# A change to a kernel

A Trainium2 kernel in raw Bass. Each change is traced through the code before it is run; then its result is given, and at the end why.

## The inputs

From the reference program:

~~~python
kernel_name = 'mk_prb_d2_jaxref_r4_60d1b3'
~~~

The reference program's inputs, by name, type and shape:

~~~text
L0_attn_x: float32 [2, 2048, 256]
L0_attn_W_z: float32 [256, 256]
L0_attn_W_params: float32 [96, 256]
L0_attn_conv_w: float32 [256, 1, 4]
L0_attn_W_dt: float32 [256, 64]
L0_attn_b_dt: float32 [256]
L0_attn_A_log: float32 [256, 16]
L0_attn_D: float32 [256]
L0_attn_W_out: float32 [256, 256]
L0_ffn_controller: float32 [256, 16, 4]
L0_ffn_f1: float32 [256, 16, 4, 64]
L0_ffn_f2: float32 [16, 4, 64, 256]
L0_ffn_bias: float32 [16, 4, 64]
L1_attn_fw_Win: float32 [256, 1024]
L1_attn_fw_convw: float32 [512, 4]
L1_attn_fw_convb: float32 [512]
L1_attn_fw_Wx: float32 [512, 48]
L1_attn_fw_Wdt: float32 [16, 512]
L1_attn_fw_bdt: float32 [512]
L1_attn_fw_Alog: float32 [512, 16]
L1_attn_fw_D: float32 [512]
L1_attn_fw_Wout: float32 [512, 256]
L1_attn_bw_Win: float32 [256, 1024]
L1_attn_bw_convw: float32 [512, 4]
L1_attn_bw_convb: float32 [512]
L1_attn_bw_Wx: float32 [512, 48]
L1_attn_bw_Wdt: float32 [16, 512]
L1_attn_bw_bdt: float32 [512]
L1_attn_bw_Alog: float32 [512, 16]
L1_attn_bw_D: float32 [512]
L1_attn_bw_Wout: float32 [512, 256]
L1_attn_fwn_w: float32 [256]
L1_attn_fwn_b: float32 [256]
L1_attn_fin_w: float32 [256]
L1_attn_fin_b: float32 [256]
L1_attn_ff_W1: float32 [256, 512]
L1_attn_ff_b1: float32 [512]
L1_attn_ff_W2: float32 [512, 256]
L1_attn_ff_b2: float32 [256]
L1_ffn_W_exp: float32 [256, 1024]
L1_ffn_b_exp: float32 [1024]
L1_ffn_up_weights: float32 [10, 512, 2, 2]
L1_ffn_up_bias: float32 [1024]
L1_ffn_down_weights: float32 [10, 512, 2, 2]
L1_ffn_W_con: float32 [1024, 256]
L1_ffn_b_con: float32 [256]
L1_ffn_down_bias: float32 [256]
~~~

## The kernel

This version passes the check below. Parts that the changes do not touch are left out, as marked.

~~~python
from contextlib import ExitStack
import concourse.bass as bass
from concourse import mybir
ALU = mybir.AluOpType
ACT = mybir.ActivationFunctionType
F32 = mybir.dt.float32
BF16 = mybir.dt.bfloat16
AX = mybir.AxisListType
P = 128
E = 256
C = E // P
B = 2
L = 2048
T = B * L
TT = 512
TC = 1024
NS = 16
KC = 4
PAD = KC - 1
LP = L + 2 * PAD
GROUPS = 4
UNITS = GROUPS * NS
CREDIT = 2
EPS = 1e-5
ds = bass.ds
class Mem:
# ... lines 27 to 29 left out
    def sb(self, name, shape, dt=F32):
        return self.ctx.enter_context(self.nc.sbuf_tensor(f"{self.tag}_{name}", shape, dt))
    def ps(self, name, shape, dt=F32):
        return self.ctx.enter_context(self.nc.psum_tensor(f"{self.tag}_{name}", shape, dt))
    def sem(self, name):
        Mem.used.append(self.nc.alloc_semaphore(name=f"{self.tag}_{name}"))
# ... lines 36 to 40 left out
def constants(nc, k):
    with ExitStack() as ctx:
# ... lines 43 to 46 left out
        def _(dve):
            dve.memset(k.mean[:], 1.0 / E)
            dve.memset(k.xn[:, :, :, 0:PAD], 0.0)
            dve.memset(k.xn[:, :, :, PAD + L:LP], 0.0).then_inc(zeroed, 1)
# ... lines 51 to 56 left out
def selectors(pool, k, built):
    pool.memset(k.sel[:], 0.0).then_inc(built, 1)
    for part in range(3):
        pool.wait_ge(built, 1 + part)
        pool.affine_select(out=k.sel[:], in_=k.sel[:], compare_op=ALU.not_equal, fill=1.0, base=-32 * part,
                           pattern=[[-1, NS], [0, P]], channel_multiplier=1).then_inc(built, 1)
def layernorm(nc, k, src, load=None, save=None, before=None):
    with ExitStack() as ctx:
# ... lines 65 to 73 left out
        logged, newton, normed, saved = m.sem("logged"), m.sem("newton"), m.sem("normed"), m.sem("saved")
# ... lines 75 to 78 left out
        def over_batches(engine, body):
            if before is None:
                with engine.Fori(0, B) as b:
                    body(b)
            else:
                for b in range(B):
# ... lines 85 to 96 left out
        def _(sp):
            if load is not None:
                def body(b):
                    for q in range(PB):
                        sp.wait_ge(centred, b * (q + 2) + 1)
                        sp.dma_start(src[:, :, ds(b * L + q * TT, TT)],
                                     load.rearrange("(c p) t -> p c t", p=P)[:, :, ds(b * L + q * TT, TT)]
# ... lines 104 to 111 left out
        def _(pool):
            pool.sem_inc(normed, 2)
            def body(b):
                for q in range(PB):
                    i = b * PB + q
                    if save is not None:
                        pool.wait_ge(before.added, 2 + (i + 1))
                        pool.dma_start(save.rearrange("(c p) t -> p c t", p=P)[:, :, ds(b * L + q * TT, TT)],
                                       src[:, :, ds(b * L + q * TT, TT)]).then_inc(saved, 16)
                    pool.wait_ge(newton, 4 + 2 * i + 2)
                    for c in range(C):
                        xs = k.xn[:, c, b, ds(PAD + q * TT, TT)]
                        ins = pool.tensor_tensor(xs, xs, rstd[:, q % 2, :], ALU.mult)
                    ins.then_inc(normed, 1)
            over_batches(pool, body)
            if save is not None:
                pool.wait_ge(saved, 16 * B * PB)
        @block.tensor
        def _(pe):
            if before is not None:
                pe.sem_inc(before.out_ready, 2)
# ... lines 133 to 135 left out
            def body(b):
                def means(q):
# ... lines 138 to 140 left out
                    if before is not None:
                        pe.wait_ge(before.added, 2 + (i + 1))
                    pe.wait_ge(centred, i + 1)
                    for c in range(C):
                        mm = pe.matmul(stat[:, q % 2, :], half_mean[:], src[:, c, ds(b * L + q * TT, TT)],
# ... lines 146 to 157 left out
        def _(act):
            act.preload_act_table_set("natural_log_exp_and_others")
# ... lines 160 to 162 left out
            def body(b):
                def squares(q):
# ... lines 165 to 167 left out
                    act.activation(sq[:, q % 2], k.xn[:, :, b, ds(PAD + q * TT, TT)], ACT.Square,
                                   scale=2.0).then_inc(squared, 1)
                def roots(q):
# ... lines 171 to 173 left out
                    act.activation(logv[:, q % 2, :], var[:, q % 2, :], ACT.Ln, bias=epst[:, 0:1]).then_inc(logged, 1)
# ... lines 175 to 181 left out
        def _(dve):
            dve.memset(epst[:], EPS)
            dve.memset(half_mean[:], 0.5 / E).then_inc(set_up, 1)
            if before is not None:
                dve.sem_inc(before.added, 2)
            dve.sem_inc(centred, 2)
            dve.sem_inc(newton, 4)
            def body(b):
                def centre(q):
                    i = b * PB + q
                    dve.wait_ge(mean_ready, i + 1)
                    for c in range(C):
                        ins = dve.scalar_tensor_tensor(
                            out=k.xn[:, c, b, ds(PAD + q * TT, TT)], in0=src[:, c, ds(b * L + q * TT, TT)], scalar=-0.5,
                            in1=stat[:, q % 2, :], op0=ALU.mult, op1=ALU.add)
                    ins.then_inc(centred, 1)
                def correct(q):
# ... lines 199 to 201 left out
                    dve.scalar_tensor_tensor(out=ra[:, j, :], in0=var[:, j, :], scalar=EPS, in1=r2[:, j, :], op0=ALU.add,
                                             op1=ALU.mult).then_inc(newton, 1)
                    dve.wait_ge(newton, 4 + 2 * i + 1)
                    dve.wait_ge(normed, 1 + i)
                    dve.scalar_tensor_tensor(out=rstd[:, j, :], in0=ra[:, j, :], scalar=-3.0, in1=r0[:, j, :],
                                             op0=ALU.add, op1=ALU.mult).then_inc(newton, 1)
                staggered(centre, correct, before and (lambda q: before.add(dve, b * PB + q, q % 2)))
            over_batches(dve, body)
def scan_counts(it, g):
    return it * UNITS + g * NS
class ScanRing:
    def __init__(self, m):
        banks = m.ps("banks", [P, 8, TT])
        self.banks = banks
# ... lines 216 to 218 left out
        self.drive = m.sb("drive", [P, 3, TC])
        self.h = m.sb("h", [P, 3, TC])
        self.prod = m.sb("prod", [P, 2, TC])
# ... lines 222 to 226 left out
        self.sum_done = m.sem("sum_done")
def flat(ap):
    return ap.rearrange("p a t -> p (a t)")
def dve_credits(dve, r):
    dve.sem_inc(r.scan_done, CREDIT)
def split_rows(dve, step, i, rows, parts, half, mid, rest):
    dve.tensor_copy(parts[0:32, :], rows).then_inc(step, 1)
    dve.wait_ge(step, i * 5 + 1)
    dve.tensor_tensor(rest, rows, parts[0:32, :], ALU.subtract).then_inc(step, 1)
# ... lines 236 to 239 left out
    dve.tensor_tensor(rest, rest, mid, ALU.subtract).then_inc(step, 1)
    dve.wait_ge(step, i * 5 + 4)
    dve.tensor_copy(parts[64:96, :], rest).then_inc(step, 1)
def mixer0(nc, k, acc):
    R = 64
    G = GROUPS
    a = k.a
    H2 = L // TC
# ... lines 248 to 254 left out
    ALL_POOL, ALL_DVE = by_pool(UNITS), by_dve(UNITS)
    c0_rows = nc.dram_tensor("c0_rows", (B * NS, L), F32, kind="Internal").ap()
    blocks = [(c, hf) for c in range(C) for hf in range(H2)]
    with ExitStack() as ctx:
        m = Mem(nc, ctx, "mix0")
        wz, wout = m.sb("wz", [P, C, E]), m.sb("wout", [P, C, E])
        wpar = m.sb("wpar", [P, C, P])
        wdt = m.sb("wdt", [P, E])
        taps, bdt, alog, dcol = m.sb("taps", [P, C, KC]), m.sb("bdt", [P, C]), m.sb("alog", [P, C, NS]), m.sb("dcol", [P, C])
        ea, neg_a, mask, keep = (m.sb(n, [P, C * NS]) for n in ("ea", "neg_a", "mask", "keep"))
# ... lines 265 to 272 stand in the diff
        rows, dtin = shared[0:32, :], shared[64:64 + R, :]
        c_row, diag = m.sb("c_row", [P, TC]), m.sb("diag", [P, 2, P])
        parts = m.sb("parts", [96, L], BF16)
        state = m.sb("state", [P, C * (NS + 1)])
        zs = m.sb("zs", [P, C, L])
        r = ScanRing(m)
        banks = r.banks
        flatb = banks[:].rearrange("p a t -> p (a t)")
        decay = [flat(banks[:, 0:2, :]), flat(banks[:, 2:4, :])]
        y_bank = banks[:, 6:8, :]
# ... lines 283 to 302 stand in the diff
        @block.sync
        def _(sp):
            sp.wait_ge(cleared, 1)
            for dst, src in (
# ... lines 307 to 311 left out
                (taps[:], a["conv_w"].rearrange("(c p) k -> p c k", p=P)),
                (bdt[:], a["b_dt"]),
                (alog[:], a["A_log"].rearrange("(c p) n -> p c n", p=P)),
                (dcol[:], a["D"]),
# ... lines 316 to 322 stand in the diff
                sp.sem_inc(rows_kept, 1)
                for i in range(UNITS):
                    if pooled(i):
                        hf = blocks[i // NS][1]
                        sp.wait_ge(pooled_ready, b * ALL_POOL + (1 + by_pool(i)))
                        sp.dma_start(c_row[:], c0_rows[ds(b * NS + i % NS, 1), hf * TC:(hf + 1) * TC].broadcast_to((P, TC))
                                     ).then_inc(row_loaded, 16)
        @block.gpsimd
# ... lines 331 to 344 stand in the diff
                    pool.wait_ge(mask_ready, b * UNITS + (i + 1))
                    pool.tensor_tensor(r.drive[:, i % 3, :], r.drive[:, i % 3, :], part(du, i // NS),
                                       ALU.add).then_inc(r.drive_ready, 1)
                def products(i):
                    pool.wait_ge(r.scan_done, CREDIT + b * UNITS + (i + 1))
                    pool.wait_ge(row_loaded, b * (16 * ALL_POOL) + 16 * (by_pool(i) + 1))
                    pool.wait_ge(r.sum_done, CREDIT + b * UNITS + (i - 1))
                    pool.tensor_tensor(r.prod[:, i % 2, :], r.h[:, i % 3, :], c_row[:], ALU.mult).then_inc(pooled_ready, 1)
                drives(0)
                for i in range(UNITS):
                    if i + 1 < UNITS:
# ... lines 356 to 359 left out
        def _(act):
            act.preload_act_table_set("natural_log_exp_and_others")
            act.wait_ge(loaded, LOADS)
            act.activation(ea[:], alog[:].rearrange("p c n -> p (c n)"), ACT.Exp).then_inc(ea_ready, 1)
# ... lines 364 to 373 stand in the diff
                act.wait_ge(rows_kept, b + 1)
                act.activation(dtin, flatb[64:128, 0:L], ACT.Copy).then_inc(par_kept, 1)
                act.activation(rows, flatb[0:32, 0:L], ACT.Copy).then_inc(par_kept, 1)
                for c in range(C):
# ... lines 378 to 404 stand in the diff
                    act.activation(r.drive[:, i % 3, :], part(dd, i // NS), ACT.Copy,
                                   scale=mask[:, at:at + 1]).then_inc(mask_ready, 1)
                def decays(i):
                    c = blocks[i // NS][0]
                    at = c * NS + i % NS
                    act.activation(decay[i % 2], part(dt, i // NS), ACT.Exp, scale=neg_a[:, at:at + 1]).then_inc(r.decay_ready, 1)
                def save_state(i):
# ... lines 412 to 415 left out
                    act.wait_ge(r.scan_done, CREDIT + b * UNITS + (i + 1))
                    act.activation(state[:, at:at + 1], r.h[:, i % 3, TC - 1:TC], ACT.Copy).then_inc(saved, 1)
                def diagonal(i):
                    at = blocks[i // NS][0] * NS + i % NS
# ... lines 420 to 427 stand in the diff
                        masked(i + 1)
                    if i:
                        save_state(i - 1)
                    if pooled(i):
                        diagonal(i)
        @block.vector
        def _(dve):
            dve.memset(wpar[:], 0.0).then_inc(cleared, 1)
            dve.memset(one[:], 1.0)
            dve.sem_inc(added, 3)
# ... lines 438 to 440 left out
            dve.tensor_scalar(neg_a[:], ea[:], -1.0, None, ALU.mult).then_inc(setup, 1)
            dve.tensor_scalar(mask[:], ea[:], 1e-5, None, ALU.is_lt).then_inc(setup, 1)
            dve.wait_ge(setup, 2)
            dve.tensor_scalar(keep[:], mask[:], -1.0, 1.0, ALU.mult, ALU.add).then_inc(setup, 1)
            dve.tensor_scalar(den[:], neg_a[:], 1e-10, None, ALU.add).then_inc(setup, 1)
            dve.wait_ge(setup, 4)
            dve.tensor_tensor(den[:], den[:], mask[:], ALU.subtract).then_inc(setup, 1)
            dve.wait_ge(setup, 5)
            dve.reciprocal(rec[:], den[:]).then_inc(setup, 1)
            dve.wait_ge(setup, 6)
            dve.tensor_tensor(rsum[:], rec[:], keep[:], ALU.mult).then_inc(setup, 1)
            dve.wait_ge(setup, 7)
# ... lines 453 to 459 stand in the diff
                        if t == 1:
                            dve.wait_ge(tap0, b * C + (c + 1))
                        else:
# ... lines 463 to 498 stand in the diff
                        dve.wait_ge(rs_ready, b * G + (g + 1))
# ... lines 500 to 514 stand in the diff
                    dve.wait_ge(r.decay_ready, b * UNITS + (i + 1))
                    dve.wait_ge(r.drive_ready, b * UNITS + (i + 1))
                    if i >= 3:
                        if pooled(i - 3):
                            dve.wait_ge(pooled_ready, b * ALL_POOL + (1 + by_pool(i - 2)))
                        else:
                            dve.wait_ge(r.prod_ready, b * ALL_DVE + by_dve(i - 2))
                        if not blocks[(i - 3) // NS][1]:
                            dve.wait_ge(saved, b * (C * NS) + (blocks[(i - 3) // NS][0] * NS + (i - 3) % NS + 1))
                    if hf:
                        dve.wait_ge(saved, b * (C * NS) + (c * NS + i % NS + 1))
                    dve.tensor_tensor_scan(r.h[:, i % 3, :], decay[i % 2], r.drive[:, i % 3, :], state[:, at:at + 1],
                                           ALU.mult, ALU.add).then_inc(r.scan_done, 1)
                def products(i):
                    at = blocks[i // NS][0] * NS + i % NS
                    dve.wait_ge(r.scan_done, CREDIT + b * UNITS + (i + 1))
                    dve.wait_ge(r.chat_ready, b * ALL_DVE + by_dve(i + 1))
                    dve.wait_ge(r.sum_done, CREDIT + b * UNITS + i - 1 if i else CREDIT + b * UNITS)
                    dve.scalar_tensor_tensor(out=r.prod[:, i % 2, :], in0=r.h[:, i % 3, :], scalar=reff[:, at:at + 1],
                                             in1=flat(r.chat), op0=ALU.mult, op1=ALU.mult).then_inc(r.prod_ready, 1)
                def gate_y(g):
                    yg = part(u, g, 1)
                    dve.wait_ge(r.sum_done, CREDIT + scan_counts(b, g) + NS)
                    dve.tensor_tensor(yg, flat(y_bank), yg, ALU.subtract).then_inc(y_step, 1)
                    dve.wait_ge(y_step, b * G + (g + 1))
                    dve.wait_ge(gate_ready, b * G + (g + 1))
                    dve.tensor_tensor(yg, yg, part(zs, g), ALU.mult).then_inc(gated, 1)
                scans(0)
                for i in range(UNITS):
                    if i + 1 < UNITS:
                        scans(i + 1)
                    if not pooled(i):
                        products(i)
# ... lines 548 to 558 stand in the diff
            pe.sem_inc(out_ready, 1)
            pe.wait_ge(loaded, LOADS)
            pe.wait_ge(setup, SETUP)
            for c in range(C):
# ... lines 563 to 578 stand in the diff
                    for q in range(2):
                        mm = pe.matmul(banks[:, dt_bank[g % 2] + q, :], wdt[64:64 + R, c * P:(c + 1) * P],
                                       dtin[:, hf * TC + q * TT:hf * TC + (q + 1) * TT], start=True, stop=True)
                    mm.then_inc(dt_ready, 1)
                def row_sums(g):
                    c, hf = blocks[g]
                    for q in range(2):
                        o = hf * TC + q * TT
# ... lines 587 to 598 stand in the diff
                    else:
                        pe.wait_ge(gate_ready, b * G + (g - 1))
                    for q in range(2):
                        for kk in range(C):
                            mm = pe.matmul(banks[:, z_bank[g] + q, :], wz[:, kk, c * P:(c + 1) * P],
# ... lines 604 to 609 stand in the diff
                def spread_c(i):
                    hf = blocks[i // NS][1]
                    for q in range(2):
                        o = hf * TC + q * TT
                        mm = pe.matmul(r.chat[:, q, :], k.sel[:, i % NS, :], parts[:, o:o + TT], start=True, stop=True)
                    mm.then_inc(r.chat_ready, 1)
                def add(i):
                    which = diag[:, by_pool(i) % 2, :] if pooled(i) else k.ident[:]
                    for q in range(2):
                        mm = pe.matmul(y_bank[:, q, :], which, r.prod[:, i % 2, q * TT:(q + 1) * TT],
                                       start=i % NS == 0, stop=True, skip_group_check=True)
                    mm.then_inc(r.sum_done, 1)
                spread_c(0)
                for i in range(UNITS):
# ... lines 624 to 626 left out
                    else:
                        pe.wait_ge(r.prod_ready, b * ALL_DVE + by_dve(i + 1))
                        after = i + 1 + pooled(i + 1)
                        if after < UNITS:
                            spread_c(after)
                    if i % NS == 0 and i:
                        pe.wait_ge(gated, b * G + i // NS)
                    add(i)
                pe.wait_ge(gated, b * G + 3)
                for n in range(G):
                    hf, c = n // C, n % C
                    if n == 2:
                        pe.wait_ge(gated, b * G + G)
                    for q in range(2):
                        o = 1 + hf * TC + q * TT
# ... lines 642 to 644 left out
                    mm.then_inc(out_ready, 1)
def experts0(nc, k, acc):
    GS, SL, F = 16, 64, 64
    NG = L // GS
    QG = TT // GS
    NQ = L // TT
# ... lines 651 to 654 left out
    z = nc.dram_tensor("slot_outputs", (B, NG, SL, E), F32, kind="Internal").ap()
    with ExitStack() as keep:
        perm_t = Mem(nc, keep, "exp").sb("perm_t", [P, T])
        with ExitStack() as ctx:
            m = Mem(nc, ctx, "exa")
            ctrl, bias = m.sb("ctrl", [P, C, P]), m.sb("bias", [P, SL // 2])
# ... lines 661 to 671 left out
            banks = m.ps("banks", [P, 8, TT])
# ... lines 673 to 681 left out
            def _(sp):
                ctl = a["controller"].rearrange("(c p) m -> p c m", p=P)
                for dst, src in ((ctrl[:, :, 0:SL], ctl), (ctrl[:, :, SL:P], ctl), (bias[:], a["bias"]),
# ... lines 685 to 688 left out
                for n in range(B * NE):
# ... lines 690 to 697 left out
            def _(pool):
                for n in range(B * NE):
# ... lines 700 to 705 left out
                for r in range(KEPT):
                    pool.wait_ge(stored[r], 16 * (2 * B * NE // KEPT))
# ... lines 708 to 712 left out
            def _(act):
# ... lines 714 to 716 left out
                def keep_tokens(i):
# ... lines 718 to 722 left out
                    act.activation(work[:, i % 2, :], flat(banks[:, 1:3, :]), ACT.Copy).then_inc(xtok_ready, 1)
                def keep_selected(i, hh):
# ... lines 725 to 727 left out
                    for v in (0, 1):
                        for c in range(C):
                            to, of = selected(i, hh, v, c)
                            ins = act.activation(to, of, ACT.Copy)
                    ins.then_inc(act_sel, 1)
# ... lines 733 to 740 left out
                for b in range(B):
# ... lines 742 to 749 left out
            def _(dve):
# ... lines 751 to 756 left out
                def choose(i):
                    lg = banks[:, 0, :].rearrange("p (g t) -> p g t", t=GS)
# ... lines 759 to 762 left out
                    dve.tensor_tensor(ltg, lg, tie[:], ALU.add).then_inc(pstep, 1)
# ... lines 764 to 772 left out
                    dve.tensor_tensor(pq[:].rearrange("p (g t) -> p g t", t=GS), ltg, parity[:],
                                      ALU.mult).then_inc(perm_ready, 1)
# ... lines 775 to 779 left out
                def keep_selected(i, hh):
# ... lines 781 to 783 left out
                    for v in (2, 3):
                        for c in range(C):
                            to, of = selected(i, hh, v, c)
                            ins = dve.tensor_copy(to, of)
                    ins.then_inc(dve_sel, 1)
                def relu(n):
# ... lines 790 to 794 left out
                    dve.tensor_tensor(inner[:, j], hidden[j].rearrange("p (s g) -> p s g", g=P),
                                      bias[:, at:at + EG // 2].unsqueeze(2).broadcast_to([P, EG // 2, P]),
# ... lines 797 to 821 left out
            def _(pe):
# ... lines 823 to 832 left out
                def turn(i):
# ... lines 834 to 911 left out
        layernorm(nc, k, acc, save=k.x1, before=Combine(acc, perm_t, z, k.ident[:]))
class Combine:
    def __init__(self, acc, perm_t, z, ident):
        self.acc, self.perm_t, self.z, self.ident = acc, perm_t, z, ident
    def place(self, m):
# ... lines 917 to 921 left out
        (self.tok_ready, self.tok_kept, self.out_ready, self.added) = (m.sem(n) for n in (
            "tok_ready tok_kept out_ready added").split())
    def load(self, sp, i, i2, j):
        zr = self.z.rearrange("b (q r h) s d -> (h s) (b q) r d", h=2, r=TT // 32)
        sp.wait_ge(self.tok_ready, 8 + i * 4 - 4)
        sp.dma_start(self.zp[:, j], zr[:, ds(i, 1)].rearrange("p q r d -> p (q r) d")).then_inc(self.z_loaded[j], 16)
    def products(self, pe, i, i2, j):
        pe.wait_ge(self.z_loaded[j], i2 * 16 + 16)
        def turned(q):
            pe.wait_ge(self.tok_kept, 2 + i * 4 + (q + 1))
            if q == 0:
                pe.wait_ge(self.added, i + 2)
# ... lines 934 to 944 left out
        turned(3).then_inc(self.out_ready, 1)
    def keep(self, act, i, j):
        for q in range(4):
            act.wait_ge(self.tok_ready, 8 + i * 4 + (q + 1))
            act.wait_ge(self.out_ready, 2 + i - 1)
            act.activation(self.tok[:, j, q, :], self.by_token[:, q % 2, 0:E], ACT.Copy).then_inc(self.tok_kept, 1)
    def add(self, dve, i, j):
        dve.wait_ge(self.out_ready, 2 + (i + 1))
        ac = self.acc[:, :, ds(i * TT, TT)]
        dve.tensor_tensor(ac, self.out[:], ac, ALU.add).then_inc(self.added, 1)
# ... lines 955 to 981 left out
def mixer1(nc, k):
# ... lines 983 to 987 left out
    SLOTS, HR = 4, 3
# ... lines 989 to 1014 left out
    with ExitStack() as ctx:
# ... lines 1016 to 1023 left out
        one, eps, zero = m.sb("one", [P, 1]), m.sb("eps", [P, 1]), m.sb("zero", [P, PAD])
# ... lines 1025 to 1032 left out
        side_in, prod = m.sb("side_in", [P, 3, TC]), m.sb("prod", [P, 2, TC])
        h = m.sb("h", [P, HR, TC])
        x = m.sb("x", [P, 2, PAD + TC])
        lin, ex = (m.sb(n, [P, TC])[:] for n in ("lin", "ex"))
# ... lines 1037 to 1040 left out
        banks = m.ps("banks", [P, 8, TT])
        drive = [flat(banks[:, 2:4, :]), flat(banks[:, 4:6, :])]
        y_bank = banks[:, 6:8, :]
        (loaded, cleared, ea_ready, setup, averaged, in_loaded, wdt_loaded, wz_loaded, wout_loaded, wout_ready,
# ... lines 1045 to 1047 left out
         exp_done, one_more, log_done, soft_step, soft_done, dtu_ready) = (m.sem(n) for n in (
# ... lines 1049 to 1067 left out
        def _(sp):
# ... lines 1069 to 1095 left out
            def load_yf(p, hf):
                if not way(p):
                    return
                if p + 1 < NP and hf == 0:
                    sp.wait_ge(soft_done, (p + 2) * MB)
# ... lines 1101 to 1160 left out
        def _(pool):
            def times_u(p, g, hf):
                pool.wait_ge(soft_done, p * MB + g + 1)
                pool.wait_ge(u_ready, p * MB + g + 1)
                ins = pool.tensor_tensor(half(dtu[:, g, :], hf), half(dt[:, g, :], hf), half(u[:, p % 2, g, :], hf), ALU.mult)
                if hf:
                    ins.then_inc(dtu_ready, 1)
            def product(un):
# ... lines 1169 to 1171 left out
                if un >= 2:
                    pool.wait_ge(sum_done, un - 1)
                pool.tensor_tensor(prod[:, un % 2, :], spread[:, i % SLOTS, :], h[:, un % HR, :],
                                   ALU.mult).then_inc(prod_ready, 1)
            def drives(un, hf):
# ... lines 1177 to 1182 left out
                ins = pool.tensor_tensor(half(side_in[:, 2, :], hf), half(spread[:, i % SLOTS, :], hf),
                                         half(dtu[:, g % MB, :], hf), ALU.mult)
                if hf:
                    ins.then_inc(pooled_ready, 1)
# ... lines 1187 to 1203 left out
        def _(act):
# ... lines 1205 to 1211 left out
            def decays(un):
# ... lines 1213 to 1215 left out
                if at % NS == 0:
                    act.wait_ge(soft_done, p * MB + at // NS + 1)
# ... lines 1218 to 1245 left out
            def skip(p, g):
                if p or g:
                    act.wait_ge(gated, p * MB + g)
                else:
                    act.wait_ge(y_opened, 1)
                act.activation(flat(y_bank), u[:, p % 2, g, :], ACT.Copy, scale=small[:, way(p), 2, g:g + 1]).then_inc(skip_done, 1)
            def silu_u(p, g):
                act.wait_ge(tap_done, p * 12 + 3 * (g + 1))
                act.activation(u[:, p % 2, g, :], u[:, p % 2, g, :], ACT.Silu).then_inc(u_ready, 1)
            def silu_z(p, g):
                act.wait_ge(skip_done, p * MB + g + 1)
                for hf in range(2):
                    key = ("z", p, g, hf)
                    act.wait_ge(full[steps.bank(*key)], steps.full(*key))
                    act.activation(half(u[:, p % 2, g, :], hf), side_bank(*key), ACT.Silu).then_inc(free[steps.bank(*key)], 1)
# ... lines 1261 to 1281 left out
            def soft_in(p, g):
                i = p * MB + g
                if i:
                    act.wait_ge(soft_done, i)
                if g == 0 and p >= WAY + 2:
                    act.wait_ge(y_out, 2 * (p - 1))
                bias = small[:, way(p), 1, g:g + 1]
                for hf in range(2):
# ... lines 1290 to 1292 left out
                    act.activation(half(ex, hf), side_bank(*key), ACT.Abs, bias=bias).then_inc(free[steps.bank(*key)], 1)
            def soft_exp(p, g):
# ... lines 1295 to 1297 left out
                act.activation(ex, ex, ACT.Exp, scale=-1.0).then_inc(exp_done, 1)
            def soft_log(p, g):
                i = p * MB + g
                act.wait_ge(exp_done, i + 1)
# ... lines 1302 to 1304 left out
                act.activation(dt[:, g, :], ex, ACT.Identity, bias=one[:]).then_inc(one_more, 1)
# ... lines 1306 to 1308 left out
                act.activation(dtu[:, g, :], ex, ACT.Ln, bias=one[:]).then_inc(log_done, 1)
# ... lines 1310 to 1317 left out
            def roots(p, hf):
# ... lines 1319 to 1324 left out
                act.activation(logv[:], side_bank(*key), ACT.Ln, bias=eps[:]).then_inc(logged, 1)
# ... lines 1326 to 1394 left out
        def _(dve):
            def centre_wout(count):
                dve.tensor_reduce(wsum[:], wout[:], axis=AX.X, op=ALU.add).then_inc(averaged, 1)
                dve.wait_ge(averaged, 2 * count + 1)
                dve.tensor_scalar(wsum[:], wsum[:], -1.0 / E, None, ALU.mult).then_inc(averaged, 1)
                dve.wait_ge(averaged, 2 * count + 2)
                for g in range(MB):
                    ins = dve.tensor_scalar(wout[:, g, :], wout[:, g, :], wsum[:, g:g + 1], None, ALU.add)
                ins.then_inc(wout_ready, 1)
# ... lines 1404 to 1412 left out
            def rest_of(p, hf):
# ... lines 1414 to 1417 left out
                dve.tensor_tensor(half(rest, hf), side_bank(*key)[0:32, :], half(parts[0:32, p % 2, :], hf),
                                  ALU.subtract).then_inc(free[steps.bank(*key)], 1)
# ... lines 1420 to 1452 left out
            def normed(p, hf, c):
# ... lines 1454 to 1456 left out
                ins = dve.scalar_tensor_tensor(out=res[:, hf, c, :], in0=res[:, hf, c, :], scalar=norm_s[:, 0, c:c + 1],
# ... lines 1458 to 1462 left out
            def joined(p, hf, c):
# ... lines 1464 to 1468 left out
                ins = dve.scalar_tensor_tensor(out=res[:, hf, c, :], in0=res[:, hf, c, :], scalar=norm_s[:, 1, c:c + 1],
# ... lines 1470 to 1550 left out
        def _(pe):
# ... lines 1552 to 1578 left out
            def step_rows(p, g):
                if p == WAY and g == 0:
                    pe.wait_ge(wdt_loaded, 16)
                if g == 0:
                    pe.wait_ge(high, 2 * p + 2)
                for hf in range(2):
                    bank = into("dt", p, g, hf)
                    mm = pe.matmul(bank, wdt[64:64 + R, g * P:(g + 1) * P], half(dtin, hf), start=True, stop=True)
                    done(mm, "dt", p, g, hf)
# ... lines 1588 to 1672 left out
def last(nc, k, out):
# ... lines 1674 to 1679 left out
    with ExitStack() as ctx:
# ... lines 1681 to 1692 left out
        banks = m.ps("banks", [P, 8, TT])
# ... lines 1694 to 1803 left out
        def _(dve):
# ... lines 1805 to 1815 left out
            def lanes(first, end):
                for s in range(first, end):
# ... lines 1818 to 1823 left out
                    for w in range(2):
                        one = mat[:, (2 * s + w) % 4, :]
# ... lines 1826 to 1829 left out
            def residual(i):
                dve.wait_ge(ff_ready, i + 1)
                dve.wait_ge(y_loaded[i % 2], 16 * (i // 2 + 1))
                for c in range(C):
                    ins = dve.scalar_tensor_tensor(out=base[:, i, c, :], in0=banks[:, 4 + c, :], scalar=vec[:, 0, c:c + 1],
                                                   in1=y[:, i % 2, c, :], op0=ALU.add, op1=ALU.add)
                ins.then_inc(summed, 1)
            def centre(i):
                dve.wait_ge(mean_ready, i + 1)
                dve.wait_ge(summed, i + 1)
                for c in range(C):
                    ins = dve.tensor_tensor(base[:, i, c, :], base[:, i, c, :], banks[:, 6, :], ALU.subtract)
                ins.then_inc(centred, 1)
            def finish(i):
# ... lines 1844 to 1858 left out
                for c in range(C):
                    dve.wait_ge(newton, 5 * i + 4 + c)
                    ins = dve.scalar_tensor_tensor(out=base[:, i, c, :], in0=base[:, i, c, :], scalar=add_b[:, c:c + 1],
# ... lines 1862 to 1865 left out
            for n in range(LANE):
                s = 1 << n
                for side in range(2):
                    ins = dve.tensor_copy(swap[:, n, :].rearrange("p (a two s) -> p a two s", two=2, s=s)[:, :, side, :],
# ... lines 1870 to 1903 left out
            for i in range(NT):
                dve.wait_ge(down_ready, i + 1)
                dve.wait_ge(finished, i + 1)
                for c in range(C):
                    ins = dve.tensor_tensor(base[:, i, c, :], banks[:, 4 + 2 * (i % 2) + c, :], base[:, i, c, :], ALU.add)
# ... lines 1909 to 2014 left out
def program(nc, a, out):
    Mem.used = []
    with ExitStack() as ctx:
# ... lines 2018 to 2027 left out
        with ExitStack() as first:
            acc = Mem(nc, first, "first").sb("acc", [P, C, T])
# ... lines 2030 to 2088 left out
~~~

## The check

Each version is built for the chip and then run in the instruction-level simulator with its race detector on. The run must end, and the outputs must be finite and agree with the reference within bounds. A version can fail by a data race, a semaphore race, a deadlock, NaN or inf, wrong values, a read of memory that it has not written, or a refusal by the build. The simulator fills memory that was never written with NaN and refuses most reads of bytes that still belong to an earlier tile.

## Change 1, to the kernel above

~~~diff
--- before.py
+++ after.py
@@ -265,8 +265,7 @@
         den, rec, reff, rsum = (m.sb(n, [P, C * NS]) for n in ("den", "rec", "reff", "rsum"))
         rsum_t = m.sb("rsum_t", [NS, C, P])
         one = m.sb("one", [P, 1])
-        u = m.sb("u", [P, C, L + 1])
-        dt = m.sb("dt", [P, C, L + 1])
+        turns = [m.sb(f"turn{j}", [P, C, L + 1]) for j in range(B)]
         du = m.sb("du", [P, C, L])
         dd = m.sb("dd", [P, C, L])
         shared = m.sb("shared", [P, L])
@@ -283,20 +282,24 @@
         z_bank = [4, 6, 4, 6]
         dt_bank = [4, 6]
         rs_bank = [0, 2]
-        lin, ex, lg, off = ([r.drive[:, 0, :], r.prod[:, 0, :]], [r.drive[:, 1, :], r.prod[:, 1, :]],
-                            [r.h[:, 0, :], zs[:, 1, 0:TC]], [r.h[:, 1, :], zs[:, 1, TC:L]])
+        lin, ex, lg = ([r.drive[:, 0, :], r.prod[:, 0, :]], [r.drive[:, 1, :], r.prod[:, 1, :]],
+                       [r.h[:, 0, :], r.h[:, 1, :]])
         mid, rest = dd[0:32, 0, 0:L // 2].bitcast(BF16), dd[0:32, 1, :]
         (loaded, cleared, ea_ready, setup, rs_turned, rs_kept, tap0, tap_done, u_ready, par_ready, par_kept, split,
-         dt_ready, abs_done, exp_done, log_done, soft_step, log_sum, soft_done, u_first, du_ready, shaped, step_ready,
+         dt_ready, abs_done, exp_done, one_more, log_done, soft_step, soft_done, u_first, du_ready, shaped, step_ready,
          rs_ready, mask_ready, saved, z_ready, gate_ready, y_step, gated, out_ready, added, sel_built,
          pooled_ready, row_loaded, rows_stored, rows_kept, diag_ready) = (m.sem(n) for n in (
              "loaded cleared ea_ready setup rs_turned rs_kept tap0 tap_done u_ready par_ready par_kept split "
-             "dt_ready abs_done exp_done log_done soft_step log_sum soft_done u_first du_ready shaped step_ready "
+             "dt_ready abs_done exp_done one_more log_done soft_step soft_done u_first du_ready shaped step_ready "
              "rs_ready mask_ready saved z_ready gate_ready y_step gated out_ready added sel_built "
              "pooled_ready row_loaded rows_stored rows_kept diag_ready").split())
         SETUP = 9
         LOADS = 9 * 16
         block = ctx.enter_context(nc.Block())
+        def u_of(b):
+            return turns[b % 2]
+        def dt_of(b):
+            return turns[1 - b % 2]
         def part(x, g, first=0):
             c, hf = blocks[g]
             return x[:, c, first + hf * TC:first + (hf + 1) * TC]
@@ -316,7 +319,7 @@
             ):
                 sp.dma_start(dst, src).then_inc(loaded, 16)
             sp.sem_inc(rows_kept, 1)
-            with sp.Fori(0, B) as b:
+            for b in range(B):
                 sp.wait_ge(par_kept, b * 2 + 2)
                 sp.dma_start(c0_rows[ds(b * NS, NS), :], rows[0:NS, :]).then_inc(rows_stored, 16)
                 sp.wait_ge(rows_stored, b * 16 + 16)
@@ -331,14 +334,9 @@
         def _(pool):
             selectors(pool, k, sel_built)
             pool.sem_inc(pooled_ready, 1)
-            with pool.Fori(0, B) as b:
-                def log_add(g):
-                    pool.wait_ge(log_done, b * G + (g + 1))
-                    pool.wait_ge(soft_step, b * 2 * G + 2 * (g + 1))
-                    pool.tensor_tensor(lg[g % 2], lg[g % 2], off[g % 2], ALU.add).then_inc(log_sum, 1)
+            for b in range(B):
+                u = u_of(b)
                 for c in range(C):
-                    log_add(H2 * c)
-                    log_add(H2 * c + 1)
                     pool.wait_ge(u_first, b * C + (c + 1))
                     pool.tensor_tensor(du[:, c, :], u[:, c, 1:L + 1], u[:, c, 0:L], ALU.subtract).then_inc(du_ready, 1)
                 def drives(i):
@@ -364,10 +362,9 @@
             act.wait_ge(rs_turned, 1)
             act.activation(rsum_t[:], banks[0:NS, 0, 0:C * P].rearrange("n (c p) -> n c p", c=C),
                            ACT.Copy).then_inc(rs_kept, 1)
-            with act.Fori(0, B) as b:
+            for b in range(B):
+                u, dt = u_of(b), dt_of(b)
                 act.wait_ge(r.scan_done, CREDIT + b * UNITS)
-                act.wait_ge(r.sum_done, CREDIT + b * UNITS)
-                act.wait_ge(out_ready, 1 + b * G)
                 for c in range(C):
                     act.activation(u[:, c, 1:L + 1], k.xn[:, c, b, 0:L], ACT.Copy, scale=taps[:, c, 0:1]).then_inc(tap0, 1)
                 act.wait_ge(par_ready, b + 1)
@@ -378,27 +375,30 @@
                     act.wait_ge(tap_done, b * 6 + 3 * (c + 1))
                     act.activation(u[:, c, 1:L + 1], u[:, c, 1:L + 1], ACT.Silu).then_inc(u_ready, 1)
                 act.preload_act_table_set("natural_log_exp_and_others")
+                act.wait_ge(r.sum_done, CREDIT + b * UNITS)
+                act.wait_ge(out_ready, 1 + b * G)
                 for g in range(G):
-                    s = g % 2
+                    s, n = g % 2, b * G + g
                     x = flatb[:, dt_bank[s] * TT:dt_bank[s] * TT + TC]
                     c = blocks[g][0]
-                    act.wait_ge(dt_ready, b * G + (g + 1))
+                    act.wait_ge(dt_ready, n + 1)
                     if g > 1:
-                        act.wait_ge(soft_done, b * G + (g - 1))
+                        act.wait_ge(soft_done, n - 1)
                     act.activation(lin[s], x, ACT.Identity, bias=bdt[:, c:c + 1])
                     act.activation(ex[s], x, ACT.Abs, bias=bdt[:, c:c + 1]).then_inc(abs_done, 1)
-                    act.wait_ge(abs_done, b * G + (g + 1))
+                    act.wait_ge(abs_done, n + 1)
                     act.activation(ex[s], ex[s], ACT.Exp, scale=-1.0).then_inc(exp_done, 1)
-                    act.wait_ge(exp_done, b * G + (g + 1))
+                    act.wait_ge(exp_done, n + 1)
+                    act.activation(part(dt, g, 1), ex[s], ACT.Identity, bias=one[:, 0:1]).then_inc(one_more, 1)
                     act.activation(lg[s], ex[s], ACT.Ln, bias=one[:, 0:1]).then_inc(log_done, 1)
-                act.preload_act_table_set("silu_and_others")
-                for g in range(G):
-                    act.wait_ge(z_ready, b * G + (g + 1))
-                    if g == 2:
-                        act.wait_ge(soft_done, b * G + G)
-                    act.activation(part(zs, g), flatb[:, z_bank[g] * TT:z_bank[g] * TT + TC], ACT.Silu).then_inc(gate_ready, 1)
-                act.preload_act_table_set("natural_log_exp_and_others")
-                act.wait_ge(step_ready, b + 1)
+                def gates():
+                    act.preload_act_table_set("silu_and_others")
+                    for g in range(G):
+                        act.wait_ge(z_ready, b * G + (g + 1))
+                        if g == 0 and b:
+                            act.wait_ge(gated, b * G)
+                        act.activation(part(zs, g), flatb[:, z_bank[g] * TT:z_bank[g] * TT + TC], ACT.Silu).then_inc(gate_ready, 1)
+                    act.preload_act_table_set("natural_log_exp_and_others")
                 def masked(i):
                     c = blocks[i // NS][0]
                     at = c * NS + i % NS
@@ -420,8 +420,14 @@
                     act.wait_ge(r.sum_done, CREDIT + b * UNITS + (i - 2))
                     act.activation(diag[:, by_pool(i) % 2, :], k.ident[:], ACT.Copy,
                                    scale=reff[:, at:at + 1]).then_inc(diag_ready, 1)
+                act.wait_ge(soft_done, b * G + G)
+                act.wait_ge(step_ready, b * C + 1)
                 masked(0)
                 for i in range(UNITS):
+                    if i == 0:
+                        act.wait_ge(step_ready, b * C + C)
+                    if i == 1:
+                        gates()
                     act.wait_ge(r.scan_done, CREDIT + b * UNITS + (i - 1) if i else CREDIT + b * UNITS)
                     decays(i)
                     if i + 1 < UNITS:
@@ -453,7 +459,13 @@
             dve.tensor_tensor(reff[:], rsum[:], mask[:], ALU.add).then_inc(setup, 1)
             dve.memset(state[:], 0.0).then_inc(setup, 1)
             dve.wait_ge(setup, SETUP)
-            with dve.Fori(0, B) as b:
+            def add_out(b, n):
+                hf, c = n // C, n % C
+                dve.wait_ge(out_ready, 1 + b * G + (n + 1))
+                ac = acc[:, c, b * L + hf * TC:b * L + (hf + 1) * TC]
+                dve.tensor_tensor(ac, flat(banks[:, 2 * n:2 * n + 2, :]), ac, ALU.add).then_inc(added, 1)
+            for b in range(B):
+                u, dt = u_of(b), dt_of(b)
                 for c in range(C):
                     uc = u[:, c, 1:L + 1]
                     for t in range(1, KC):
@@ -463,36 +475,41 @@
                             dve.wait_ge(tap_done, b * 6 + (3 * c + t - 1))
                         dve.scalar_tensor_tensor(out=uc, in0=k.xn[:, c, b, t:t + L], scalar=taps[:, c, t:t + 1],
                                                  in1=uc, op0=ALU.mult, op1=ALU.add).then_inc(tap_done, 1)
+                    if b:
+                        add_out(b - 1, 2 * c)
+                        add_out(b - 1, 2 * c + 1)
                 dve.wait_ge(par_kept, b * 2 + 2)
                 split_rows(dve, split, b, rows, parts, None, mid, rest)
                 for c in range(C):
                     dve.wait_ge(u_ready, b * C + (c + 1))
                     dve.tensor_copy(u[:, c, 0:1], u[:, c, 1:2]).then_inc(u_first, 1)
+                if b:
+                    dve.wait_ge(saved, b * C * NS)
                 for c in range(C):
                     dve.wait_ge(u_first, b * C + (c + 1))
                     dve.tensor_scalar(state[:, 1 + c * (NS + 1):(c + 1) * (NS + 1)], keep[:, c * NS:(c + 1) * NS],
                                       u[:, c, 0:1], None, ALU.mult)
                 dve.wait_ge(split, b * 5 + 5)
-                def rounded_off(g):
-                    s = g % 2
-                    dve.wait_ge(exp_done, b * G + (g + 1))
-                    if g > 1:
-                        dve.wait_ge(log_sum, b * G + (g - 1))
-                    dve.tensor_scalar(off[s], ex[s], 1.0, -1.0, ALU.add, ALU.add).then_inc(soft_step, 1)
-                    dve.wait_ge(soft_step, b * 2 * G + (2 * g + 1))
-                    dve.scalar_tensor_tensor(out=off[s], in0=off[s], scalar=-1.0, in1=ex[s], op0=ALU.mult,
-                                             op1=ALU.add).then_inc(soft_step, 1)
                 def step_size(g):
-                    dve.wait_ge(log_sum, b * G + (g + 1))
-                    dve.scalar_tensor_tensor(out=part(dt, g, 1), in0=lin[g % 2], scalar=0.0, in1=lg[g % 2], op0=ALU.max,
+                    s, n = g % 2, b * G + g
+                    now = part(dt, g, 1)
+                    dve.wait_ge(one_more, n + 1)
+                    dve.scalar_tensor_tensor(out=now, in0=now, scalar=-1.0, in1=ex[s], op0=ALU.add,
+                                             op1=ALU.subtract).then_inc(soft_step, 1)
+                    dve.wait_ge(log_done, n + 1)
+                    dve.wait_ge(soft_step, 2 * n + 1)
+                    dve.tensor_tensor(lg[s], lg[s], now, ALU.subtract).then_inc(soft_step, 1)
+                    dve.wait_ge(soft_step, 2 * n + 2)
+                    dve.scalar_tensor_tensor(out=now, in0=lin[s], scalar=0.0, in1=lg[s], op0=ALU.max,
                                              op1=ALU.add).then_inc(soft_done, 1)
                 def shape(c):
+                    n = b * C + c
                     dve.wait_ge(soft_done, b * G + 2 * (c + 1))
                     dve.tensor_copy(dt[:, c, 0:1], dt[:, c, 1:2]).then_inc(shaped, 1)
-                    dve.wait_ge(shaped, b * 2 * C + (2 * c + 1))
+                    dve.wait_ge(shaped, 2 * n + 1)
                     dve.tensor_tensor(dd[:, c, :], u[:, c, 0:L], dt[:, c, 0:L], ALU.mult).then_inc(shaped, 1)
-                    dve.wait_ge(shaped, b * 2 * C + (2 * c + 2))
-                    dve.wait_ge(du_ready, b * C + (c + 1))
+                    dve.wait_ge(shaped, 2 * n + 2)
+                    dve.wait_ge(du_ready, n + 1)
                     dve.tensor_tensor(dd[:, c, :], dd[:, c, :], du[:, c, :], ALU.subtract)
                     for hf in range(H2):
                         g = c * H2 + hf
@@ -500,15 +517,12 @@
                         rs = flatb[:, rs_bank[g % 2] * TT:rs_bank[g % 2] * TT + TC]
                         ins = dve.scalar_tensor_tensor(out=part(u, g, 1), in0=rs, scalar=dcol[:, c:c + 1],
                                                        in1=part(u, g, 1), op0=ALU.subtract, op1=ALU.mult)
-                    return ins
+                    ins.then_inc(step_ready, 1)
                 for c in range(C):
-                    rounded_off(H2 * c)
-                    rounded_off(H2 * c + 1)
                     step_size(H2 * c)
                     step_size(H2 * c + 1)
-                    ins = shape(c)
-                ins.then_inc(step_ready, 1)
-                dve.wait_ge(step_ready, b + 1)
+                    shape(c)
+                dve.wait_ge(step_ready, b * C + C)
                 def scans(i):
                     c, hf = blocks[i // NS]
                     at = c * (NS + 1) + i % NS + 1
@@ -548,11 +562,8 @@
                     if i % NS == 0 and i:
                         gate_y(i // NS - 1)
                 gate_y(G - 1)
-                for n in range(G):
-                    hf, c = n // C, n % C
-                    dve.wait_ge(out_ready, 1 + b * G + (n + 1))
-                    ac = acc[:, c, ds(b * L + hf * TC, TC)]
-                    dve.tensor_tensor(ac, flat(banks[:, 2 * n:2 * n + 2, :]), ac, ALU.add).then_inc(added, 1)
+            for n in range(G):
+                add_out(B - 1, n)
         @block.tensor
         def _(pe):
             pe.sem_inc(r.sum_done, CREDIT)
@@ -563,16 +574,19 @@
                 mm = pe.transpose(banks[0:NS, 0, c * P:(c + 1) * P], rsum[:, c * NS:(c + 1) * NS], k.ident[:])
             mm.then_inc(rs_turned, 1)
             pe.wait_ge(rs_kept, 1)
-            with pe.Fori(0, B) as b:
-                pe.wait_ge(added, 3 + b * G - 2)
+            for b in range(B):
+                u, dt = u_of(b), dt_of(b)
+                if b:
+                    pe.wait_ge(added, 3 + b * G - 2)
                 for q in range(4):
                     for c in range(C):
                         mm = pe.matmul(banks[:, q, :], wpar[:, c, :], k.xn[:, c, b, PAD + q * TT:PAD + (q + 1) * TT],
                                        start=c == 0, stop=c == C - 1)
                 mm.then_inc(par_ready, 1)
-                pe.wait_ge(par_kept, b * 2 + 2)
-                pe.wait_ge(added, 3 + b * G)
-                for g in range(G):
+                if b:
+                    pe.wait_ge(added, 3 + b * G)
+                pe.wait_ge(par_kept, b * 2 + 1)
+                def step_rows(g):
                     c, hf = blocks[g]
                     if g > 1:
                         pe.wait_ge(abs_done, b * G + (g - 1))
@@ -587,12 +601,7 @@
                         mm = pe.matmul(banks[:, rs_bank[g % 2] + q, :], rsum_t[:, c, :], rows[0:NS, o:o + TT],
                                        start=True, stop=True)
                     mm.then_inc(rs_ready, 1)
-                row_sums(0)
-                row_sums(1)
-                pe.wait_ge(soft_step, b * 2 * G + 2 * H2 + 1)
-                row_sums(2)
-                row_sums(3)
-                for g in range(G):
+                def gate_rows(g):
                     c, hf = blocks[g]
                     if g < 2:
                         pe.wait_ge(abs_done, b * G + (g + 3))
@@ -604,6 +613,21 @@
                                            k.xn[:, kk, b, hf * TC + q * TT + PAD:hf * TC + (q + 1) * TT + PAD],
                                            start=kk == 0, stop=kk == C - 1)
                     mm.then_inc(z_ready, 1)
+                step_rows(0)
+                step_rows(1)
+                pe.wait_ge(par_kept, b * 2 + 2)
+                row_sums(0)
+                row_sums(1)
+                step_rows(2)
+                step_rows(3)
+                gate_rows(0)
+                gate_rows(1)
+                pe.wait_ge(step_ready, b * C + 1)
+                row_sums(2)
+                row_sums(3)
+                pe.wait_ge(step_ready, b * C + C)
+                gate_rows(2)
+                gate_rows(3)
                 pe.wait_ge(sel_built, 4)
                 pe.wait_ge(split, b * 5 + 5)
                 pe.wait_ge(gate_ready, b * G + G)
~~~

### Trace

1. Diff in order.
 - SBUF: `u`, `dt` become `turns[0]`, `turns[1]`, each [P, C, L+1], swapped per batch. `off` and the use of `zs` as scratch go; `lg` is h slots 0 and 1.
 - Semaphores: `log_sum` is replaced by `one_more`.
 - SP: python loop over b.
 - Pool: python loop, `log_add` removed.
 - ACT: python loop; the `sum_done` and `out_ready` waits move below the taps and Silu; an Identity writes `part(dt, g, 1)`; the gates move to i == 1; `step_ready` counts C per batch.
 - DVE: `add_out` is deferred into the next batch's taps; a `saved` wait is new; `step_size` is rewritten.
 - PE: order of step_rows, row_sums, gate_rows; `par_kept` split into +1 and +2; `added` waits only for b = 1.

2. Space and names. Two [P, 2, 2049] fp32 tensors replace two of the same shape, so SBUF does not grow. ACT, DVE, PE and Pool each bind `u` (and `dt`) at the top of their b loop, and the nested functions are called in the same iteration. The printed helpers no longer use `off` or `log_sum`.

3. ACT at b = 1 writes taps into `u_of(1)` = turns[1], which was dt of b = 0. Could a b = 0 reader remain? Its readers are decays (ACT), shape (DVE) and the one_more/step_size pair. ACT first waits `scan_done` >= 2 + 64, so all 64 scans are complete, each behind its `decay_ready`. Shape preceded `step_ready`. The out matmuls and gate_y still running use turns[0]. Ordered.

4. `dt_of(1)` = turns[0], still u of b = 0 for the output matmuls. ACT writes it first in `part(dt, g, 1)`, after `out_ready` >= 1 + 4 = 5. PE starts that semaphore at 1 and adds one per n, so 5 means all four output products have read u. gate_y's writes came before, through `gated`. Closed.

5. Scratch at b = 1: lin, ex and lg occupy drive 0/1, prod 0/1 and h 0/1. `scan_done` 66 frees drive; `sum_done` >= 2 + 64 frees prod, and since each add needs its product, h's product readers are done as well. save_state's reads of h are done too: the hf = 1 scans wait for `saved` before they post `scan_done`. Both waits precede the g loop, so moving them below the Silu exposes nothing: the instructions above them write only u, dtin and rows, and read banks 0-3 behind `par_ready`. dtin and rows have their b = 0 PE and DVE readers behind scan_done, and the DMA reader behind `rows_kept` >= 2.

6. Softplus value. Old: off = ex - ((ex+1)-1), then lg + off. New: now = ((1+ex)-1) - ex = -off, then lg - now. Same sum. Waits for n = 0: one_more 1, log_done 1, soft_step 1, soft_step 2. For n = 7: one_more 8, log_done 8, soft_step 15 and 16. Each same-engine read after write has its semaphore, which the Trainium skill's VectorE page requires. At g = 2 ACT overwrites lin[0], ex[0], lg[0] after soft_done >= bG + 1, which is step_size(0) complete; at g = 3, bG + 2. Good.

7. PE banks within a batch. par fills 0-3. step_rows(0), (1) write 4-7 after par_kept 2b+1; ACT's first of its two par_kept increments is on dtin, and ScalarE is strict FIFO, so that value means dtin is written. row_sums(0), (1) overwrite 0-3 only after 2b+2, when both copies out have ended. step_rows(2) overwrites bank 4 after abs_done bG+1, and lin's read precedes Abs on ACT. gate_rows(0) writes 4-5 after abs_done bG+3, gate_rows(1) writes 6-7 after bG+4. row_sums(2), (3) overwrite 0-3 after step_ready 2b+1, whose increment sits on shape(0)'s last read of banks 0-3. gate_rows(2) needs gate_ready bG+1, gate_rows(3) bG+2. No bank is met by two engines.

8. Is there a cycle? shape(0) needs rs_ready 2, and row_sums(0), (1) are before step_rows(2). ACT g = 2 needs dt_ready 3 and soft_done 1; DVE gives the latter without waiting on g = 2. gate_rows(0) on PE needs ACT g = 2, which follows. step_ready 1, then row_sums(2), (3), then shape(1), then step_ready 2. ACT then runs decays(0), masked(1), then gates(); PE's gate_rows(2), (3) were released by step_ready 2 and by gates 0 and 1 in turn. DVE's scans(0) needs decay 1 and drive 1; scans(1) waits for decays(1), behind gates, which do not depend on a scan of this batch. spread_c(0) waits gate_ready G, satisfied by gates. The line of masked's wait is left out; its index is unchanged. No cycle appears.

9. Early `masked(0)`: it writes drive 0 = lin[0] after soft_done bG+4, so every lin read is finished, and reads dd of c = 0 after step_ready 2b+1. masked(1) also has c = 0. decays(0) writes banks 0-1, which shape(1) reads; the step_ready 2b+2 wait at i == 0 separates them. decays(1), after gates, writes 2-3. Fine.

10. Deferred adds. DVE b = 1: c = 0 taps need tap0 3, which ACT gives without waiting for any add. add_out(0, 0), (0, 1) raise added 3 to 5. PE waits 3+4-2 = 5, then overwrites 0-3. After c = 1 taps, adds 2 and 3 reach 7; PE waits 7 before banks 4-7. ACT waits par_ready only after both tap0, and DVE waits par_kept only after all four adds, so neither blocks the other. At the end `add_out(1, n)` waits 6..9, the last being 1 + 4 + 4. At b = 0 the missing `added` waits were met by the credit of 3; the setup transpose's bank is closed by rs_kept.

11. Remaining reuse at b = 1. state: `saved` >= 32 equals C·NS saves for the hf = 0 blocks, and DVE waits `scan_done` 66 before its last product of b = 0, so the scans' reads are done. zs: gates wait `gated` >= 4, all gate_y done; at b = 0 zs has no earlier user now. du: Pool writes after u_first 3, and its DVE reader in shape of b = 0 is long past. mid/rest in dd: split_rows starts after par_kept 4, later on ACT than every masked read. parts: spread_c reads precede par_ready on PE, hence that par_kept. Column 0 of each turn is rewritten by the u_first copy or the shaped copy before its read.

12. Weighing. The riskiest new access is ACT's Identity into turns[0] at b = 1, while the last output products of b = 0 may be reading it; `act.wait_ge(out_ready, 1 + b * G)` closes it. The next is par into banks 0-3 beside the deferred adds, closed by `added` 5. No unordered access, cycle, stale read or changed value was found; the forecast is a pass.

Verdict before the run: it passes the check (chance of passing: 87 in 100).

### Result

The version passed the check. It also gave the right result on a Trainium2 chip.

## Why change 1 passed

A near version failed with a data race:

~~~text
PsumBankConflict: PSUM bank conflict (core 0): Activation WRITE(mix0_banks) and the earlier PE WRITE(mix0_banks) both use PSUM bank 0, partitions 0-31, and nothing orders them: the earlier instruction is PE instruction #63 and engine Activation is only synchronized with PE instructions through #54.
Prior Instruction I-3182 :  PE Matmult wait:S[mix0_step_ready]>=1 out=[dt.float32@mix0_banks_set:[[4096, 128], [1, 512]]] in=[dt.float32@mix0_shared_set:[[2048, 16], [1, 512]], dt.float32@mix0_rsum_t_set+128:[[256, 16], [1, 128]]] start_tensor_calc=True stop_tensor_calc=True tile_size=(32, 128) tile_position=(0, 0) 
[cut]
~~~

From that version to this one:

~~~diff
--- before.py
+++ after.py
@@ -425,7 +425,8 @@
                 masked(0)
                 for i in range(UNITS):
+                    if i == 0:
+                        act.wait_ge(step_ready, b * C + C)
                     if i == 1:
                         gates()
-                        act.wait_ge(step_ready, b * C + C)
                     act.wait_ge(r.scan_done, CREDIT + b * UNITS + (i - 1) if i else CREDIT + b * UNITS)
                     decays(i)
~~~

The tight place is the first decay. `masked(0)` now starts after `step_ready` >= `b * C + 1`, the same value that releases `row_sums(2)` and `row_sums(3)` on PE. Those write `rs_bank` 0 and 2, that is banks 0-1 and 2-3, while `decays(0)` on ACT writes `decay[0]`, banks 0-1.

The line that orders them is `act.wait_ge(step_ready, b * C + C)` at `i == 0`. DVE posts that second increment at the end of `shape(1)`, whose reads of these banks wait for `rs_ready` up to `b * G + 4`. So both row sums are written and read before ACT touches bank 0.

The near version placed this wait under `i == 1`, after `gates()`, so `decays(0)` ran with only `step_ready` >= 1 behind it. The message names exactly this: an Activation write of `mix0_banks` against PE I-3182, which waits `S[mix0_step_ready]>=1` and reads `mix0_rsum_t_set+128`, the c = 1 half, so it belongs to `row_sums(2)` of b = 0.

The deciding rule is the message's: two engines on one bank and the same partitions need an order. The PSUM page of the Trainium skill says the same per bank and quadrant. Before the change, one increment came after both shapes, and `act.wait_ge(step_ready, b + 1)` protected the decays.

The trace in hindsight. The forecast was right. Step 9 decided it: it saw that `decays(0)` writes banks 0-1, which `shape(1)` still reads, and closed that on the wait at `i == 0`. Step 12 ranked other accesses as riskier, the Identity into `turns[0]` and the deferred adds; the near version's failure lay in step 9's place. One sentence of step 8 is false: it says that the line of a wait in `masked` is left out. The kernel's line numbers show that `masked` is printed whole and holds no wait of its own. The reuse of `drive` is guarded by the printed `scan_done` wait at the head of the loop, so the forecast does not suffer. The pass in the simulator and the right result on the chip agree with the orderings of steps 3 to 11.

To carry over. When one completion count is split per channel block so that an engine can start earlier, check each early instruction against what the same early value releases on other engines, bank by bank.
